# A change to a kernel

A Trainium2 kernel in raw Bass. Each change is traced through the code before it is run; then its result is given, and at the end why.

## The inputs

From the reference program:

~~~python
kernel_name = 'mk_dlrm_tower_d1_rec_r8_2b36f3'
~~~

The reference program's inputs, by name, type and shape:

~~~text
dense_ctx: float32 [2048, 16]
ids: int32 [2048, 16]
tbl_0: float32 [1250, 256]
tbl_1: float32 [12500, 256]
tbl_2: float32 [1000, 256]
tbl_3: float32 [12500, 256]
tbl_4: float32 [1250, 256]
tbl_5: float32 [1250, 256]
tbl_6: float32 [12500, 256]
tbl_7: float32 [12500, 256]
tbl_8: float32 [1000, 256]
tbl_9: float32 [12500, 256]
tbl_10: float32 [1250, 256]
tbl_11: float32 [12500, 256]
tbl_12: float32 [1250, 256]
tbl_13: float32 [12500, 256]
tbl_14: float32 [1000, 256]
tbl_15: float32 [1000, 256]
W_top1: float32 [64, 512]
b_top1: float32 [512]
W_top2: float32 [512, 256]
b_top2: float32 [256]
W_top3: float32 [256, 1]
L0_rec_Ws: float32 [3, 16, 256]
L0_rec_bs: float32 [3, 16]
~~~

## The kernel

This version passes the check below. Lines that stand in the diff are not repeated here, as marked.

~~~python
from contextlib import ExitStack
import numpy as np
import concourse.bass as bass
from concourse import mybir
FP32 = mybir.dt.float32
BF16 = mybir.dt.bfloat16
INT32 = mybir.dt.int32
UINT32 = mybir.dt.uint32
ALU = mybir.AluOpType
ACT = mybir.ActivationFunctionType
AX = mybir.AxisListType
VOCABS = [1250, 12500, 1000, 12500, 1250, 1250, 12500, 12500, 1000, 12500, 1250, 12500, 1250, 12500, 1000, 1000]
P = 128
BATCH = 2048
F = 16
E = 256
EC = E // P
ROWS = P // F
TILES = BATCH // ROWS
PAIR = 2
STEPS = TILES // PAIR
GROUPS = BATCH // P
PER = STEPS // GROUPS
TILES_G = PAIR * PER
BLOCKS = PAIR * EC * ROWS
WRAP = F + F // 2
SHIFTS = F // 2
PAIRS = SHIFTS * F + F // 2
SUM_COLS = PAIR * PAIRS
POOL_BLOCKS = 2
VECTOR_BLOCKS = BLOCKS - POOL_BLOCKS
J = 4
R = P // J
G4 = F // 4
DENSE = 16
HID1, HID2 = 512, 256
H1, H2 = HID1 // P, HID2 // P
EMB_RING = 8
# ... lines 39 to 65 stand in the diff
def at_least(eng, sem, value):
# ... lines 67 to 73 stand in the diff
            return ctx.enter_context(nc.sbuf_tensor(name, shape, dt))
        def ps(name, shape):
            return ctx.enter_context(nc.psum_tensor(name, shape, FP32))
        def sem(name):
            return ctx.enter_context(nc.semaphore(name))
# ... lines 79 to 91 stand in the diff
        ids_sb = sb("ids_sb", [P, TILES], INT32)
        rows_sb = sb("rows_sb", [P, TILES], INT32)
        id_lim = sb("id_lim", [P, 2], INT32)
        id_lim_f = sb("id_lim_f", [P, 2])
        ident_sb = sb("ident_sb", [P, P])
        w_sb = sb("w_sb", [P, EC, 2, 2 * F])
        wp_sb = sb("wp_sb", [P, EC, 2 * F])
        bias_sb = sb("bias_sb", [P, 1])
        bias_in = sb("bias_in", [P, 2 * F])
        parts_sb = sb("parts_sb", [P, 3])
        bias_hi = sb("bias_hi", [P, 2 * F], BF16)
        bias_mid = sb("bias_mid", [P, 2 * F], BF16)
        bias_lo = sb("bias_lo", [P, 2 * F], BF16)
        rest_hi = sb("rest_hi", [P, 2 * F])
        rest_mid = sb("rest_mid", [P, 2 * F])
        bias_part = sb("bias_part", [P, 2, 2 * F])
        bias_wide = sb("bias_wide", [P, 2, F * F], BF16)
        ones_sb = sb("ones_sb", [P, P], BF16)
        own_sb = sb("own_sb", [P, F])
# ... lines 111 to 118 stand in the diff
        h1 = sb("h1", [P, HID1])
# ... lines 120 to 132 stand in the diff
        later_in = sem("later_in")
        top_in = sem("top_in")
        setup = sem("setup")
        rows_ready = sem("rows_ready")
        ones_ready = sem("ones_ready")
        bias_ready = sem("bias_ready")
        gathered = [sem(f"gathered{j}") for j in range(EMB_RING)]
        turned = sem("turned")
        emb_t_ready = sem("emb_t_ready")
        prods_dve = sem("prods_dve")
        prods_other = [sem(f"prods_other{j}") for j in range(PRODS_RING)]
        sums_done = sem("sums_done")
        relu0_ready = sem("relu0_ready")
        own_sum_ready = sem("own_sum_ready")
        z0_ready = sem("z0_ready")
        diag_ready = sem("diag_ready")
        z0_done = sem("z0_done")
        z0_taken = sem("z0_taken")
        proj_done = sem("proj_done")
        proj_ready = sem("proj_ready")
        z_wide_ready = [sem(f"z_wide_ready{k}") for k in range(2)]
        outer_done = sem("outer_done")
        outer_relu = sem("outer_relu")
        fold_done = [sem(f"fold_done{k}") for k in range(2)]
        z_ready = [sem(f"z_ready{k}") for k in range(2)]
        z_t_done = sem("z_t_done")
        h0_ready = sem("h0_ready")
        h1_done = sem("h1_done")
        h1_ready = sem("h1_ready")
        h2_done = sem("h2_done")
        h2_ready = sem("h2_ready")
        y_done = sem("y_done")
        y_ready = sem("y_ready")
# ... lines 166 to 181 stand in the diff
        def emb_blocks(k):
            return emb_t[:, k % EMB_T_RING, :].rearrange("p (n w) -> p n w", w=WRAP)
        def prod_blocks(k):
            return prods[:, k % PRODS_RING, :].rearrange("p (n k) -> p n k", k=PAIRS)
        def multiply(eng, k, b0, b1, own, done):
            x = emb_blocks(k)[:, b0:b1, :]
            step = [list(d) for d in x.ap]
            shifted = bass.AP(x.tensor, x.offset + 1, [step[0], step[1], [1, SHIFTS - 1], [1, F]])
            every = own.rearrange("p n (u f) -> p n u f", u=1).broadcast_to([P, b1 - b0, SHIFTS - 1, F])
            out = prod_blocks(k)[:, b0:b1, F:SHIFTS * F].rearrange("p n (s f) -> p n s f", f=F)
            eng.tensor_tensor(out, every, shifted, ALU.mult).then_inc(done, 1)
        block = ctx.enter_context(nc.Block())
        @block.sync
        def _(sp):
            sp.dma_start(ids_sb[:], ids_t).then_inc(ids_in, 16)
            sp.dma_start(id_lim[:], id_limits).then_inc(ids_in, 16)
            sp.dma_start(ident_sb[:], ident).then_inc(consts_in, 16)
            sp.dma_start(w_sb[:], w_cols).then_inc(consts_in, 16)
            sp.dma_start(bias_sb[:], biases).then_inc(consts_in, 16)
            sp.dma_start(bias_in[:], bias_rows).then_inc(bias_in_done, 16)
            sp.dma_start(parts_sb[:], bias_parts).then_inc(bias_in_done, 16)
            sp.dma_start(wp_sb[:], w_proj).then_inc(later_in, 16)
            sp.dma_start(own_sb[:], own_field).then_inc(later_in, 16)
            sp.dma_start(row_sb[:], row_mask).then_inc(later_in, 16)
# ... lines 206 to 212 stand in the diff
            sp.dma_start(b_cols[:, 0:H1], b_cols1).then_inc(top_in, 16)
            sp.dma_start(b_cols[:, H1:], b_cols2).then_inc(top_in, 16)
            sp.wait_ge(y_ready, GROUPS)
            sp.dma_start(y_out, y_sb[:]).then_inc(y_stored, 16)
            sp.wait_ge(y_stored, 16)
        @block.gpsimd
        def _(pool):
            nc.gpsimd.memset(ones_sb[:], 1.0).then_inc(ones_ready, 1)
            pool.wait_ge(rows_ready, 1)
            def gather(k, t):
                if k < STEPS:
                    if t == 0:
                        at_least(pool, turned, k - EMB_RING + 1)
                    rows = rows_sb[:, PAIR * k + t:PAIR * k + t + 1].bitcast(UINT32)
                    nc.gpsimd.indirect_dma_start(
                        out=emb[:, k % EMB_RING, t * E:(t + 1) * E], out_offset=None, in_=tables,
                        in_offset=bass.IndirectOffsetOnAxis(ap=rows, axis=0)).then_inc(gathered[k % EMB_RING], 16)
            def half_shift(k):
                if k < STEPS:
                    pool.wait_ge(emb_t_ready, 2 * (k + 1))
                    at_least(pool, sums_done, k - PRODS_RING + 1)
                    x = emb_blocks(k)
                    nc.gpsimd.tensor_tensor(prod_blocks(k)[:, :, SHIFTS * F:], x[:, :, 0:SHIFTS], x[:, :, SHIFTS:F],
                                            ALU.mult).then_inc(prods_other[k % PRODS_RING], 1)
            def last_blocks(k):
                if k < STEPS:
                    multiply(nc.gpsimd, k, VECTOR_BLOCKS, BLOCKS, emb_blocks(k)[:, VECTOR_BLOCKS:, 0:F],
                             prods_other[k % PRODS_RING])
            def z0_spread(g):
                pool.wait_ge(z0_ready, g + 1)
                at_least(pool, z0_done, g)
                z = z0_rows[:, g % 2, :].rearrange("p (q j u) -> p j q u", j=J, u=1).broadcast_to([P, J, G4, ROWS])
                m = row_sb[:].rearrange("p (a b r) -> p a b r", a=1, b=1).broadcast_to([P, J, G4, ROWS])
                nc.gpsimd.tensor_tensor(z0_diag[:].rearrange("p (j q r) -> p j q r", j=J, q=G4), z, m,
                                        ALU.mult).then_inc(diag_ready, 1)
            def z_spread(k, g):
# ... lines 249 to 255 stand in the diff
                                        ALU.mult).then_inc(z_wide_ready[k], 1)
            for k in range(LEAD):
                for t in range(PAIR):
                    gather(k, t)
            pool.wait_ge(later_in, N_LATER * 16)
            for slot in range(-1, LAST_SLOT + 1):
                gather(slot + 1 + LEAD, 0)
                half_shift(slot + 1)
                gather(slot + 1 + LEAD, 1)
                last_blocks(slot + 1)
                if (g := group_at(slot, Z0_DIAG)) is not None:
                    z0_spread(g)
                for k in range(2):
                    if (g := group_at(slot, Z_BUILD[k])) is not None:
                        z_spread(k, g)
        @block.vector
        def _(dve):
            dve.wait_ge(ids_in, 2 * 16)
            nc.vector.tensor_copy(id_lim_f[:], id_lim[:]).then_inc(setup, 1)
            dve.wait_ge(setup, 1)
            nc.vector.tensor_scalar(rows_sb[:], ids_sb[:], 0.0, id_lim_f[:, 0:1], ALU.max, ALU.min).then_inc(setup, 1)
            dve.wait_ge(setup, 2)
            nc.vector.tensor_scalar(rows_sb[:], rows_sb[:], id_lim_f[:, 1:2], None, ALU.add).then_inc(rows_ready, 1)
            dve.wait_ge(bias_in_done, N_BIAS * 16)
            nc.vector.tensor_copy(bias_hi[:], bias_in[:]).then_inc(setup, 1)
            dve.wait_ge(setup, 3)
            nc.vector.tensor_tensor(rest_hi[:], bias_in[:], bias_hi[:], ALU.subtract).then_inc(setup, 1)
            dve.wait_ge(setup, 4)
            nc.vector.tensor_copy(bias_mid[:], rest_hi[:]).then_inc(setup, 1)
            dve.wait_ge(setup, 5)
            nc.vector.tensor_tensor(rest_mid[:], rest_hi[:], bias_mid[:], ALU.subtract).then_inc(setup, 1)
            dve.wait_ge(setup, 6)
            nc.vector.tensor_copy(bias_lo[:], rest_mid[:]).then_inc(setup, 1)
            dve.wait_ge(setup, 7)
            nc.vector.tensor_scalar(bias_part[:, 0, :], bias_hi[:], parts_sb[:, 0:1], None, ALU.mult).then_inc(setup, 1)
            dve.wait_ge(setup, 8)
            nc.vector.scalar_tensor_tensor(out=bias_part[:, 1, :], in0=bias_mid[:], scalar=parts_sb[:, 1:2],
                                           in1=bias_part[:, 0, :], op0=ALU.mult, op1=ALU.add).then_inc(setup, 1)
            dve.wait_ge(setup, 9)
            nc.vector.scalar_tensor_tensor(out=rest_mid[:], in0=bias_lo[:], scalar=parts_sb[:, 2:3],
                                           in1=bias_part[:, 1, :], op0=ALU.mult, op1=ALU.add).then_inc(setup, 1)
            dve.wait_ge(setup, 10)
            b = rest_mid[:].rearrange("p (k u o) -> p k u o", k=2, u=1).broadcast_to([P, 2, F, F])
            nc.vector.tensor_copy(bias_wide[:].rearrange("p k (f o) -> p k f o", o=F), b).then_inc(bias_ready, 1)
            def products(k):
                if k < STEPS:
                    dve.wait_ge(emb_t_ready, 2 * (k + 1))
                    at_least(dve, sums_done, k - PRODS_RING + 1)
                    own = turn_ps[:, k % 2, :].rearrange("p (n f) -> p n f", f=F)[:, 0:VECTOR_BLOCKS, :]
                    multiply(nc.vector, k, 0, VECTOR_BLOCKS, own, prods_dve)
            def finish0(g):
                dve.wait_ge(relu0_ready, 3 * PER * (g + 1))
                nc.vector.tensor_reduce(own_sum[:], own0[:, g % 2, :, :], AX.X, ALU.add).then_inc(own_sum_ready, 1)
                dve.wait_ge(own_sum_ready, g + 1)
                at_least(dve, diag_ready, g - 1)
                nc.vector.scalar_tensor_tensor(out=z0_rows[:, g % 2, :], in0=pair_sum[:, g % 2, :], scalar=2.0,
                                               in1=own_sum[:], op0=ALU.mult, op1=ALU.add).then_inc(z0_ready, 1)
            def turn_proj(g):
                dve.wait_ge(proj_done, g + 1)
# ... lines 315 to 325 stand in the diff
                if (g := group_at(slot, Z0_FIN)) is not None:
                    finish0(g)
                if (g := group_at(slot, TURN_P)) is not None:
                    turn_proj(g)
                for k in range(2):
                    if (g := group_at(slot, REDUCE[k])) is not None:
                        reduce_fields(k, g)
        @block.scalar
        def _(act):
            act.wait_ge(consts_in, N_CONSTS * 16)
            nc.scalar.activation(h1[:, 0:1], bias_sb[:], ACT.Relu)
            def take_turned(k):
                if k < STEPS:
                    act.wait_ge(turned, k + 1)
                    old = k - EMB_T_RING
                    at_least(act, sums_done, old + 1)
                    at_least(act, proj_done, old // PER + 1)
                    src = turn_ps[:, k % 2, :].rearrange("p (n f) -> p n f", f=F)
                    out = emb_blocks(k)
                    nc.scalar.copy(out[:, :, 0:F], src).then_inc(emb_t_ready, 1)
                    nc.scalar.copy(out[:, :, F:WRAP], src[:, :, 0:F // 2]).then_inc(emb_t_ready, 1)
            def squares(k):
                if k < STEPS:
                    act.wait_ge(emb_t_ready, 2 * (k + 1))
                    at_least(act, sums_done, k - PRODS_RING + 1)
                    nc.scalar.square(prod_blocks(k)[:, :, 0:F], emb_blocks(k)[:, :, 0:F]).then_inc(prods_other[k % PRODS_RING], 1)
            def relu_pairs(k):
                if k < STEPS:
                    g, i = divmod(k, PER)
                    act.wait_ge(sums_done, k + 1)
# ... lines 356 to 364 stand in the diff
                act.wait_ge(outer_done, ROUND_NO[k, g, q] + 1)
# ... lines 366 to 393 stand in the diff
                squares(k)
            for slot in range(LAST_SLOT + 1):
                if slot == HIDDEN1 - 2:
# ... lines 397 to 408 stand in the diff
            pe.wait_ge(consts_in, N_CONSTS * 16)
            def wait_gathered(k):
# ... lines 411 to 425 stand in the diff
                                                   ident_sb[:])
                    last.then_inc(turned, 1)
            def sum_pairs(k):
# ... lines 429 to 435 stand in the diff
                    for c in range(EC):
                        for odd in range(2):
# ... lines 438 to 478 stand in the diff
                y = proj_b[:, g % PT_RING, :].rearrange("p (f k o) -> p k f o", f=F, k=2)
                for h in range(HALF_G):
                    for j in range(J):
                        last = nc.tensor.matmul(outer_ps[:, j, h * F * F:(h + 1) * F * F],
                                                z_wide[j * R:(j + 1) * R, k, q * HALF_G + h, :],
# ... lines 484 to 519 stand in the diff
            for slot in range(LAST_SLOT + 1):
                if slot == PROJ:
                    pe.wait_ge(later_in, N_LATER * 16)
                    pe.wait_ge(ones_ready, 1)
                    pe.wait_ge(bias_ready, 1)
                if slot == HIDDEN1 - 2:
                    pe.wait_ge(top_in, N_TOP * 16)
                turn(slot + 2)
# ... lines 528 to 542 stand in the diff
    in_32 = np.arange(P) % R
    return dict(
        id_limits=np.tile(np.stack([np.array(VOCABS) - 1, np.cumsum([0] + VOCABS[:-1])], axis=1).astype(np.int32), (ROWS, 1)),
        ident=np.eye(P, dtype=np.float32),
        bias_parts=(in_32[:, None] == np.arange(3)[None, :]).astype(np.float32),
        own_field=(field_of[:, None] == np.arange(F)[None, :]).astype(np.float32),
        row_mask=(row_of[:, None] == np.arange(ROWS)[None, :]).astype(np.float32),
        sample_mask=(in_32[:, None] == np.arange(R)[None, :]).astype(np.float32),
        fold_sel=(np.arange(P)[:, None] // 4 == np.arange(R)[None, :]).astype(np.float32))
def kernel(**inputs):
    import concourse.bacc as bacc
    from concourse.bass_utils import run_bass_kernel_spmd
    x = {name: np.asarray(a) for name, a in inputs.items()}
    ids = x["ids"].reshape(GROUPS, J, G4, ROWS, F).transpose(3, 4, 0, 2, 1).reshape(P, TILES)
    w = x["L0_rec_Ws"].reshape(3, F, EC, P).transpose(3, 0, 2, 1)
    w_cols = np.zeros((P, EC, 2, 2 * F), w.dtype)
    w_cols[:, :, 0, :F] = w[:, 0]
    w_cols[:, :, 1, F:] = w[:, 0]
    b = x["L0_rec_bs"]
    const = shape_constants()
    arrays = {
        "tables": np.concatenate([x[f"tbl_{i}"] for i in range(F)], axis=0),
        "ids_t": ids, "id_limits": const["id_limits"], "ident": const["ident"],
        "w_cols": w_cols, "biases": np.tile(b[0].reshape(F, 1), (ROWS, 1)),
# ... lines 567 to 574 stand in the diff
    arrays = {name: np.ascontiguousarray(a) for name, a in arrays.items()}
    nc = bacc.Bacc("TRN2", target_bir_lowering=False, num_devices=1)
    args = [nc.dram_tensor(name, a.shape, mybir.dt.from_np(a.dtype), kind="ExternalInput").ap() for name, a in arrays.items()]
    y = nc.dram_tensor("y", (1, BATCH), FP32, kind="ExternalOutput").ap()
    build(nc, *args, y)
    r = run_bass_kernel_spmd(nc, [arrays], core_ids=[0])
    return r.results[0]["y"].reshape(BATCH, 1)
~~~

## The check

Each version is built for the chip and then run in the instruction-level simulator with its race detector on. The run must end, and the outputs must be finite and agree with the reference within bounds. A version can fail by a data race, a semaphore race, a deadlock, NaN or inf, wrong values, a read of memory that it has not written, or a refusal by the build. The simulator fills memory that was never written with NaN and refuses most reads of bytes that still belong to an earlier tile.

## Change 1, to the kernel above

~~~diff
--- before.py
+++ after.py
@@ -39,27 +39,24 @@
 EMB_T_RING = 16
 PRODS_RING = 3
 PT_RING = 2
-CAT_RING = 2
 LEAD = 4
 HALF_G = 2
 TURNS = G4 // HALF_G
-PROJ, Z0_FIN, TURN_P, Z0_DIAG, Z0_SUM = 10, 9, 11, 9, 10
-Z_BUILD = (11, 15)
+PROJ, Z0_FIN, TURN_P, Z0_DIAG, Z0_SUM = 11, 9, 13, 9, 10
+Z_BUILD = (11, 16)
 ROUNDS = (12, 16)
-FOLD = (14, 19)
-REDUCE = (15, 20)
+FOLD = (14, 18)
+REDUCE = (16, 20)
 Z_T, HIDDEN1, HIDDEN2, OUTPUT = 21, 23, (25, 28), 31
 LAST_SLOT = PER * (GROUPS - 1) + OUTPUT
 ROUND_ORDER = sorted((PER * g + ROUNDS[k] + q, k, g, q) for g in range(GROUPS) for k in range(2) for q in range(TURNS))
 ROUND_NO = {(k, g, q): n for n, (_, k, g, q) in enumerate(ROUND_ORDER)}
 ROUND_AT = {s: (k, g, q) for s, k, g, q in ROUND_ORDER}
-WIDE_ORDER = sorted([(PER * g + at, what, g) for g in range(GROUPS) for what, at in
-                     (("proj", PROJ), ("fold0", FOLD[0]), ("fold1", FOLD[1]), ("hidden1", HIDDEN1))])
-WIDE_AT = {s: (what, g) for s, what, g in WIDE_ORDER}
-WIDE_BEFORE = {(b[1], b[2]): (a[1], a[2]) for a, b in zip(WIDE_ORDER, WIDE_ORDER[1:])}
 SIDE_ORDER = sorted([(PER * g + at, what, g) for g in range(GROUPS) for what, at in
                      (("z0", Z0_SUM), ("z_t", Z_T), ("h2a", HIDDEN2[0]), ("h2b", HIDDEN2[1]), ("y", OUTPUT))])
 SIDE_AT = {s: (what, g) for s, what, g in SIDE_ORDER}
+CAT = 3 * F + DENSE
+PROJ_BANK, FOLD_BANK, H1_BANK = 0, (0, 1), 2
 def group_at(slot, offset):
     g, rest = divmod(slot - offset, PER)
     return g if rest == 0 and 0 <= g < GROUPS else None
@@ -67,7 +64,7 @@
     if value > 0:
         eng.wait_ge(sem, value)
 def build(nc, tables, ids_t, id_limits, ident, w_cols, biases, bias_rows, bias_parts, w_proj, own_field, row_mask,
-          sample_mask, fold_sel, dense_t, w_top1, b_cols1, w_top2, b_cols2, w_top3, y_out):
+          sample_mask, fold_sel, dense_b, w_top1, b_cols1, w_top2, b_cols2, w_top3, y_out):
     ctx = ExitStack()
     with ctx:
         def sb(name, shape, dt=FP32):
@@ -79,13 +76,13 @@
         emb = sb("emb", [P, EMB_RING, PAIR * E])
         emb_t = sb("emb_t", [P, EMB_T_RING, BLOCKS * WRAP])
         prods = sb("prods", [P, PRODS_RING, BLOCKS * PAIRS])
-        relu0 = sb("relu0", [P, PAIR, PAIRS - F])
+        relu0 = sb("relu0", [P, 2, PAIR, PAIRS - F])
         pair_sum = sb("pair_sum", [P, 2, TILES_G])
         own0 = sb("own0", [P, 2, TILES_G, F])
         own_sum = sb("own_sum", [P, TILES_G])
         z0_rows = sb("z0_rows", [P, 2, TILES_G])
         z0_diag = sb("z0_diag", [P, P])
-        z_cat = sb("z_cat", [P, CAT_RING, 3 * F])
+        z_cat = sb("z_cat", [P, GROUPS, CAT])
         z_wide = sb("z_wide", [P, 2, G4, R * 4])
         proj_b = sb("proj_b", [P, PT_RING, F * 2 * F])
         relu_k = sb("relu_k", [P, 2, TURNS, J, HALF_G, F * F])
@@ -111,8 +108,8 @@
         row_sb = sb("row_sb", [P, ROWS])
         sample_sb = sb("sample_sb", [P, R])
         fold_sb = sb("fold_sb", [P, R])
-        h0 = sb("h0", [3 * F + DENSE, BATCH])
-        w1_sb = sb("w1_sb", [3 * F + DENSE, HID1])
+        h0 = sb("h0", [P, 2, P])
+        w1_sb = sb("w1_sb", [2 * CAT, HID1])
         w2_sb = sb("w2_sb", [P, H1, HID2])
         w3_sb = sb("w3_sb", [P, H2])
         b_cols = sb("b_cols", [P, H1 + H2])
@@ -120,13 +117,9 @@
         h2 = sb("h2", [P, HID2])
         y_sb = sb("y_sb", [1, BATCH])
         turn_ps = ps("turn_ps", [P, 2, PAIR * E])
-        sum_ps = ps("sum_ps", [P, 512])
+        sum_ps = ps("sum_ps", [P, 2, 512])
         outer_ps = ps("outer_ps", [P, J, 512])
-        wide_ps = ps("wide_ps", [P, 512])
-        z0_ps = sum_ps[:, SUM_COLS:SUM_COLS + F]
-        z_t_ps = sum_ps[0:3 * F, SUM_COLS + F:SUM_COLS + F + P]
-        h2_ps = sum_ps[:, SUM_COLS + F:SUM_COLS + F + P]
-        y_ps = sum_ps[0:1, SUM_COLS + F:SUM_COLS + F + P]
+        SIDE = slice(SUM_COLS + F, SUM_COLS + F + P)
         ids_in = sem("ids_in")
         consts_in = sem("consts_in")
         bias_in_done = sem("bias_in_done")
@@ -166,16 +159,10 @@
         y_stored = sem("y_stored")
         N_CONSTS, N_BIAS, N_LATER, N_TOP = 3, 2, 5, 6
         N_OTHER = 3
-        def wait_wide(eng, what, g):
-            if (what, g) in WIDE_BEFORE:
-                kind, n = WIDE_BEFORE[what, g]
-                done, count = {"proj": (proj_ready, n + 1), "fold0": (z_ready[0], n + 1), "fold1": (z_ready[1], n + 1),
-                               "hidden1": (h1_ready, H1 * (n + 1))}[kind]
-                eng.wait_ge(done, count)
         def wait_side(eng, slot):
-            before = [(kind, n) for at, kind, n in SIDE_ORDER if at <= slot]
-            if before:
-                kind, n = before[-1]
+            earlier = [(kind, n) for at, kind, n in SIDE_ORDER if at <= slot and (slot - at) % 2 == 0]
+            if earlier:
+                kind, n = earlier[-1]
                 done, count = {"z0": (z0_taken, n + 1), "z_t": (h0_ready, n + 1), "h2a": (h2_ready, H2 * n + 1),
                                "h2b": (h2_ready, H2 * n + 2), "y": (y_ready, n + 1)}[kind]
                 eng.wait_ge(done, count)
@@ -206,7 +193,7 @@
             sp.dma_start(sample_sb[:], sample_mask).then_inc(later_in, 16)
             sp.dma_start(fold_sb[:], fold_sel).then_inc(later_in, 16)
             sp.wait_ge(gathered[2], PAIR * 16)
-            sp.dma_start(h0[3 * F:, :], dense_t).then_inc(top_in, 16)
+            sp.dma_start(z_cat[:, :, 3 * F:], dense_b).then_inc(top_in, 16)
             sp.dma_start(w1_sb[:], w_top1).then_inc(top_in, 16)
             sp.dma_start(w2_sb[:], w_top2).then_inc(top_in, 16)
             sp.dma_start(w3_sb[:], w_top3).then_inc(top_in, 16)
@@ -249,7 +236,7 @@
                 pool.wait_ge(z0_taken if k == 0 else z_ready[0], g + 1)
                 if g > 0:
                     pool.wait_ge(outer_done, ROUND_NO[k, g - 1, TURNS - 1] + 1)
-                z = z_cat[:, g % CAT_RING, k * F:(k + 1) * F].rearrange("p (q u a) -> p q u a", q=G4, u=1)
+                z = z_cat[:, g, k * F:(k + 1) * F].rearrange("p (q u a) -> p q u a", q=G4, u=1)
                 m = sample_sb[:].rearrange("p (q r a) -> p q r a", q=1, a=1)
                 nc.gpsimd.tensor_tensor(z_wide[:, k, :, :].rearrange("p q (r a) -> p q r a", a=4),
                                         z.broadcast_to([P, G4, R, 4]), m.broadcast_to([P, G4, R, 4]),
@@ -315,11 +302,11 @@
                 if g >= PT_RING:
                     dve.wait_ge(outer_done, ROUND_NO[1, g - PT_RING, TURNS - 1] + 1)
                 nc.vector.transpose(proj_b[:, g % PT_RING, :].rearrange("p (f m) -> p f m", f=F),
-                                    wide_ps[:].rearrange("p (s f) -> p f s", f=F)).then_inc(proj_ready, 1)
+                                    outer_ps[:, PROJ_BANK, :].rearrange("p (s f) -> p f s", f=F)).then_inc(proj_ready, 1)
             def reduce_fields(k, g):
                 dve.wait_ge(fold_done[k], g + 1)
-                nc.vector.tensor_reduce(z_cat[:, g % CAT_RING, (k + 1) * F:(k + 2) * F],
-                                        wide_ps[:, 0:F * F].rearrange("p (f o) -> p o f", o=F),
+                nc.vector.tensor_reduce(z_cat[:, g, (k + 1) * F:(k + 2) * F],
+                                        outer_ps[:, FOLD_BANK[k], 0:F * F].rearrange("p (f o) -> p o f", o=F),
                                         AX.X, ALU.add).then_inc(z_ready[k], 1)
             for slot in range(LAST_SLOT + 1):
                 products(slot)
@@ -356,9 +343,9 @@
                     if i == 0:
                         at_least(act, z0_ready, g - 1)
                     for t in range(PAIR):
-                        nc.scalar.activation(relu0[:, t, :], sum_ps[:, t * PAIRS + F:(t + 1) * PAIRS], ACT.Relu, bias=bias_sb[:, 0:1],
+                        nc.scalar.activation(relu0[:, k % 2, t, :], sum_ps[:, k % 2, t * PAIRS + F:(t + 1) * PAIRS], ACT.Relu, bias=bias_sb[:, 0:1],
                                              accum_out=pair_sum[:, g % 2, PAIR * i + t:PAIR * i + t + 1]).then_inc(relu0_ready, 1)
-                    own = sum_ps[:, 0:SUM_COLS].rearrange("p (t k) -> p t k", k=PAIRS)[:, :, 0:F]
+                    own = sum_ps[:, k % 2, 0:SUM_COLS].rearrange("p (t k) -> p t k", k=PAIRS)[:, :, 0:F]
                     nc.scalar.activation(own0[:, g % 2, PAIR * i:PAIR * (i + 1), :], own, ACT.Relu,
                                          bias=bias_sb[:, 0:1]).then_inc(relu0_ready, 1)
             def relu_round(k, g, q):
@@ -366,28 +353,29 @@
                 at_least(act, fold_done[k], g)
                 nc.scalar.activation(relu_k[:, k, q, :, :, :].rearrange("p j h n -> p (j h n)"),
                                      outer_ps[:].rearrange("p j n -> p (j n)"), ACT.Relu).then_inc(outer_relu, 1)
-            def take_side(what, g):
+            def take_side(slot, what, g):
                 if what == "z0":
                     act.wait_ge(z0_done, g + 1)
-                    at_least(act, z_t_done, g - CAT_RING + 1)
-                    nc.scalar.copy(z_cat[:, g % CAT_RING, 0:F], z0_ps).then_inc(z0_taken, 1)
+                    nc.scalar.copy(z_cat[:, g, 0:F], sum_ps[:, slot % 2, SUM_COLS:SUM_COLS + F]).then_inc(z0_taken, 1)
                 elif what == "z_t":
                     act.wait_ge(z_t_done, g + 1)
-                    nc.scalar.copy(h0[0:3 * F, g * P:(g + 1) * P], z_t_ps).then_inc(h0_ready, 1)
+                    at_least(act, h1_done, g - 1)
+                    nc.scalar.copy(h0[:, g % 2, :], sum_ps[:, slot % 2, SIDE]).then_inc(h0_ready, 1)
                 elif what in ("h2a", "h2b"):
                     i = 0 if what == "h2a" else 1
                     act.wait_ge(h2_done, H2 * g + i + 1)
                     at_least(act, y_done, g)
-                    nc.scalar.activation(h2[:, i * P:(i + 1) * P], h2_ps, ACT.Relu,
+                    nc.scalar.activation(h2[:, i * P:(i + 1) * P], sum_ps[:, slot % 2, SIDE], ACT.Relu,
                                          bias=b_cols[:, H1 + i:H1 + i + 1]).then_inc(h2_ready, 1)
                 else:
                     act.wait_ge(y_done, g + 1)
-                    nc.scalar.copy(y_sb[:, g * P:(g + 1) * P], y_ps).then_inc(y_ready, 1)
+                    nc.scalar.copy(y_sb[:, g * P:(g + 1) * P], sum_ps[0:1, slot % 2, SIDE]).then_inc(y_ready, 1)
             def relu_hidden1(g):
                 act.wait_ge(h1_done, g + 1)
                 at_least(act, h2_done, H2 * g)
                 for i in range(H1):
-                    nc.scalar.activation(h1[:, i * P:(i + 1) * P], wide_ps[:, i * P:(i + 1) * P], ACT.Relu,
+                    src = outer_ps[:, H1_BANK + i % 2, i // 2 * P:(i // 2 + 1) * P]
+                    nc.scalar.activation(h1[:, i * P:(i + 1) * P], src, ACT.Relu,
                                          bias=b_cols[:, i:i + 1]).then_inc(h1_ready, 1)
             for k in range(2):
                 take_turned(k)
@@ -397,12 +385,12 @@
                     act.wait_ge(top_in, N_TOP * 16)
                 if slot - 1 in ROUND_AT:
                     relu_round(*ROUND_AT[slot - 1])
-                take_turned(slot + 2)
                 if (g := group_at(slot - 1, HIDDEN1)) is not None:
                     relu_hidden1(g)
+                take_turned(slot + 2)
                 relu_pairs(slot)
                 if slot in SIDE_AT:
-                    take_side(*SIDE_AT[slot])
+                    take_side(slot, *SIDE_AT[slot])
                 squares(slot + 2)
         @block.tensor
         def _(pe):
@@ -411,15 +399,15 @@
                 if k < STEPS:
                     pe.wait_ge(gathered[k % EMB_RING], PAIR * 16 * (k // EMB_RING + 1))
             def wait_sums_read(slot):
-                at_least(pe, relu0_ready, 3 * min(slot, STEPS))
+                at_least(pe, relu0_ready, 3 * min(slot - 1, STEPS - (slot - STEPS) % 2))
             def turn(k):
                 if k < STEPS:
                     if k < 2:
                         wait_gathered(k)
                     at_least(pe, prods_dve, k - 1)
                     for i in range(PAIR * EC):
-                        if i == 2 and k - 3 in SIDE_AT:
-                            wait_side(pe, k - 3)
+                        if i == 2 and k - 4 in SIDE_AT:
+                            wait_side(pe, k - 4)
                         if i == 3:
                             wait_sums_read(k - 2)
                         last = nc.tensor.transpose(turn_ps[:, k % 2, i * P:(i + 1) * P], emb[:, k % EMB_RING, i * P:(i + 1) * P],
@@ -429,7 +417,7 @@
                 if k < STEPS:
                     if k >= STEPS - 2:
                         pe.wait_ge(prods_dve, k + 1)
-                        wait_side(pe, k - 1)
+                        wait_side(pe, k - 2)
                         wait_sums_read(k)
                     pe.wait_ge(prods_other[k % PRODS_RING], N_OTHER * (k // PRODS_RING + 1))
                     x = prods[:, k % PRODS_RING, :].rearrange("p (t c r k) -> p c r t k", t=PAIR, c=EC, r=ROWS)
@@ -438,41 +426,51 @@
                             for s in range(ROWS // 2):
                                 if (c, odd, s) == (1, 1, 2):
                                     wait_gathered(k + 3)
-                                if (c, odd, s) == (1, 1, 3) and k in WIDE_AT:
-                                    wait_wide(pe, *WIDE_AT[k])
-                                last = nc.tensor.matmul(sum_ps[s * 2 * F:(s + 1) * 2 * F, 0:SUM_COLS], w_sb[:, c, odd, :],
+                                if (c, odd, s) == (1, 1, 3) and (g := group_at(k, PROJ)) is not None and g > 0:
+                                    pe.wait_ge(outer_relu, ROUND_NO[1, g - 1, TURNS - 1] + 1)
+                                last = nc.tensor.matmul(sum_ps[s * 2 * F:(s + 1) * 2 * F, k % 2, 0:SUM_COLS], w_sb[:, c, odd, :],
                                                         x[:, c, 2 * s + odd, :, :], start=c == 0 and odd == 0,
                                                         stop=c == EC - 1 and odd == 1)
                     last.then_inc(sums_done, 1)
             def side(slot, what, g):
                 if slot >= STEPS - 2:
                     wait_sums_read(slot)
-                    wait_side(pe, slot - 1)
+                    wait_side(pe, slot - 2)
                 if what == "z0":
                     pe.wait_ge(diag_ready, g + 1)
-                    nc.tensor.matmul(z0_ps, z0_diag[:], own_sb[:], start=True, stop=True).then_inc(z0_done, 1)
+                    nc.tensor.matmul(sum_ps[:, slot % 2, SUM_COLS:SUM_COLS + F], z0_diag[:], own_sb[:],
+                                     start=True, stop=True).then_inc(z0_done, 1)
                 elif what == "z_t":
                     pe.wait_ge(z_ready[1], g + 1)
-                    nc.tensor.matmul(z_t_ps, z_cat[:, g % CAT_RING, :], ident_sb[:], start=True, stop=True).then_inc(z_t_done, 1)
+                    for half in range(2):
+                        last = nc.tensor.matmul(sum_ps[half * CAT:(half + 1) * CAT, slot % 2, SIDE], z_cat[:, g, :], ident_sb[:],
+                                                start=True, stop=True)
+                    last.then_inc(z_t_done, 1)
                 elif what in ("h2a", "h2b"):
                     i = 0 if what == "h2a" else 1
                     pe.wait_ge(h1_ready, H1 * (g + 1))
                     for a in range(H1):
-                        last = nc.tensor.matmul(h2_ps, w2_sb[:, a, i * P:(i + 1) * P], h1[:, a * P:(a + 1) * P],
+                        last = nc.tensor.matmul(sum_ps[:, slot % 2, SIDE], w2_sb[:, a, i * P:(i + 1) * P], h1[:, a * P:(a + 1) * P],
                                                 start=a == 0, stop=a == H1 - 1)
                     last.then_inc(h2_done, 1)
                 else:
                     pe.wait_ge(h2_ready, H2 * (g + 1))
                     for i in range(H2):
-                        last = nc.tensor.matmul(y_ps, w3_sb[:, i:i + 1], h2[:, i * P:(i + 1) * P], start=i == 0, stop=i == H2 - 1)
+                        last = nc.tensor.matmul(sum_ps[0:1, slot % 2, SIDE], w3_sb[:, i:i + 1], h2[:, i * P:(i + 1) * P],
+                                                start=i == 0, stop=i == H2 - 1)
                     last.then_inc(y_done, 1)
             def outer_round(k, g, q):
-                at_least(pe, outer_relu, ROUND_NO[k, g, q])
+                if q > 0:
+                    pe.wait_ge(outer_relu, ROUND_NO[k, g, q])
                 b = bias_wide[:, k, :].rearrange("p (h n) -> p h n", h=1).broadcast_to([P, HALF_G, F * F])
                 for j in range(J):
-                    if q == 0 and j == 1:
-                        pe.wait_ge(proj_ready, g + 1)
-                    if q == 0 and j == 2:
+                    if q == 0 and j == 0:
+                        pe.wait_ge(proj_ready if k == 0 else z_ready[0], g + 1)
+                    if q == 0 and j == 1 and k == 0:
+                        at_least(pe, z_ready[1], g)
+                    if q == 0 and j == 2 and k == 1:
+                        at_least(pe, h1_ready, H1 * g)
+                    if q == 0 and j == 3:
                         pe.wait_ge(z_wide_ready[k], g + 1)
                     nc.tensor.matmul(outer_ps[:, j, :], ones_sb[j * R:(j + 1) * R, :], b[j * R:(j + 1) * R, :, :],
                                      start=True, stop=False)
@@ -484,36 +482,30 @@
                                                 y[j * R:(j + 1) * R, k, :, :], start=False, stop=h == HALF_G - 1)
                 last.then_inc(outer_done, 1)
             def project(g):
+                if g > 0 and PER * g + PROJ >= STEPS:
+                    pe.wait_ge(outer_relu, ROUND_NO[1, g - 1, TURNS - 1] + 1)
                 pe.wait_ge(emb_t_ready, 2 * PER * (g + 1))
                 x = emb_t[:, g % 2 * PER:(g % 2 + 1) * PER, :].rearrange("p (q a) (t c r w) -> p a t c q r w",
                                                                          a=2, t=PAIR, c=EC, r=ROWS)
                 for c in range(EC):
                     for j in range(J):
-                        last = nc.tensor.matmul(wide_ps[j * R:(j + 1) * R, :], wp_sb[:, c, :],
+                        last = nc.tensor.matmul(outer_ps[j * R:(j + 1) * R, PROJ_BANK, :], wp_sb[:, c, :],
                                                 x[:, j // 2, j % 2, c, :, :, 0:F], start=c == 0, stop=c == EC - 1)
                 last.then_inc(proj_done, 1)
             def fold(k, g):
                 pe.wait_ge(outer_relu, ROUND_NO[k, g, TURNS - 1] + 1)
                 for q in range(G4):
                     for j in range(J):
-                        last = nc.tensor.matmul(wide_ps[j * R:(j + 1) * R, 0:F * F], fold_sb[:],
+                        last = nc.tensor.matmul(outer_ps[j * R:(j + 1) * R, FOLD_BANK[k], 0:F * F], fold_sb[:],
                                                 relu_k[:, k, q // HALF_G, j, q % HALF_G, :], start=q == 0, stop=q == G4 - 1)
                 last.then_inc(fold_done[k], 1)
             def hidden1(g):
                 pe.wait_ge(h0_ready, g + 1)
                 for i in range(H1):
-                    last = nc.tensor.matmul(wide_ps[:, i * P:(i + 1) * P], w1_sb[:, i * P:(i + 1) * P], h0[:, g * P:(g + 1) * P],
-                                            start=True, stop=True)
+                    rows = slice(i % 2 * CAT, (i % 2 + 1) * CAT)
+                    last = nc.tensor.matmul(outer_ps[:, H1_BANK + i % 2, i // 2 * P:(i // 2 + 1) * P], w1_sb[rows, i * P:(i + 1) * P],
+                                            h0[rows, g % 2, :], start=True, stop=True)
                 last.then_inc(h1_done, 1)
-            def wide(what, g):
-                if what == "proj":
-                    project(g)
-                elif what == "fold0":
-                    fold(0, g)
-                elif what == "fold1":
-                    fold(1, g)
-                else:
-                    hidden1(g)
             turn(0)
             turn(1)
             wait_gathered(2)
@@ -528,15 +520,15 @@
                 if slot in SIDE_AT:
                     side(slot, *SIDE_AT[slot])
                 sum_pairs(slot)
-                if slot >= STEPS and slot in WIDE_AT:
-                    wait_wide(pe, *WIDE_AT[slot])
-                by_32 = slot in WIDE_AT and WIDE_AT[slot][0] in ("proj", "fold0", "fold1")
-                if by_32:
-                    wide(*WIDE_AT[slot])
+                if (g := group_at(slot, PROJ)) is not None:
+                    project(g)
+                for k in range(2):
+                    if (g := group_at(slot, FOLD[k])) is not None:
+                        fold(k, g)
                 if slot in ROUND_AT:
                     outer_round(*ROUND_AT[slot])
-                if slot in WIDE_AT and not by_32:
-                    wide(*WIDE_AT[slot])
+                if (g := group_at(slot, HIDDEN1)) is not None:
+                    hidden1(g)
 def shape_constants():
     row_of = np.arange(P) // F
     field_of = np.arange(P) % F
@@ -567,8 +559,8 @@
         "bias_rows": np.tile(b[1:3].reshape(1, 2 * F), (P, 1)), "bias_parts": const["bias_parts"],
         "w_proj": w[:, 1:3].transpose(0, 2, 1, 3).reshape(P, EC, 2 * F),
         "own_field": const["own_field"], "row_mask": const["row_mask"], "sample_mask": const["sample_mask"],
-        "fold_sel": const["fold_sel"], "dense_t": x["dense_ctx"].T,
-        "w_top1": x["W_top1"], "b_cols1": x["b_top1"].reshape(H1, P).T,
+        "fold_sel": const["fold_sel"], "dense_b": x["dense_ctx"].reshape(GROUPS, P, DENSE).transpose(1, 0, 2),
+        "w_top1": np.concatenate([x["W_top1"], x["W_top1"]], axis=0), "b_cols1": x["b_top1"].reshape(H1, P).T,
         "w_top2": x["W_top2"].reshape(H1, P, HID2).transpose(1, 0, 2), "b_cols2": x["b_top2"].reshape(H2, P).T,
         "w_top3": x["W_top3"].reshape(H2, P).T,
     }
~~~

### Trace

1. The diff, hunk by hunk.
 - Constants: the wide/side tables change. PROJ is 11, TURN_P 13, Z_BUILD[1] 16, FOLD (14, 18), REDUCE (16, 20). CAT is 64.
 - Buffers: `relu0` doubled, `z_cat` per group, `h0` [P, 2, P], `w1_sb` 128 rows.
 - PSUM: `sum_ps` takes two banks. `wide_ps` is gone; its uses go to `outer_ps` banks 0, 1 and 2/3.
 - `wait_wide` removed; `wait_side` goes by slot parity.
 - SP: dense context now lands in `z_cat[:, :, 3 * F:]`.
 - Pool and DVE: `z_cat` and `outer_ps` indices only.
 - ACT: `k % 2` and `slot % 2` banks; `relu_hidden1` moves ahead of `take_turned`.
 - PE: waits lag two slots; z_t is written twice; rounds get per-bank waits; hidden1 uses 64-row halves.
 - Host: `dense_b`, stacked `w_top1`.

2. Space and shapes. PSUM is 2 + 2 + 4 = 8 banks, exactly the eight there are. SBUF per partition: `z_cat` 384 to 4096 bytes, `relu0` +960, `h0` 8192 to 1024; it shrinks. SUM_COLS is 272, so SIDE is 288:416, inside 512. `dense_b` is (128, 16, 16), matching `z_cat[:, :, 48:]`, and N_TOP still counts six DMAs.

3. Can PE overwrite a `sum_ps` bank that ACT still reads? Slot s writes bank s%2. `turn(s+2)` waits first: `wait_side(pe, k - 4)` is the side at s-2, and `wait_sums_read(s)` asks 3*(s-1), steps 0 to s-2. At s=10 that is 27, through step 8, the previous user of bank 0. At slot 2 it asks 3, step 0. ACT reads a side only after `relu_pairs(slot)` waited for `sums_done` slot+1, so PE has left that bank and is in the other. Closed while turns run.

4. The tail, where turns stop at slot 125. `sum_pairs(126)` asks min(125, 128) = 125, through step 124; `sum_pairs(127)` asks min(126, 127) = 126, through step 125. Both right. Slot 129 has a side, h2a for g=13, in bank 1. It asks min(128, 128-1) = 127, steps through 126, but bank 1 was last filled by step 127, so 128 is needed. The parity term is the wrong way round. Is the read otherwise ordered?

5. Slot 129 also runs `wait_side(127)`. The last odd side at or before 127 is y for g=12, slot 8*12+31 = 127, so `y_ready` must reach 13. ACT issues that copy after `relu_pairs(127)`. It then waits `h1_ready` for 4*14, incremented in ACT slot 128, later still. The Trainium skill's TensorE page says ScalarE is strict FIFO, and its PSUM page says engine-attached updates fire on completion. The later increments therefore follow the step-127 reads. Slot 130 asks 128, stricter than needed but reachable. Later odd slots come after 129. The weak count is covered.

6. has_written in `sum_ps`. The side's group finishes before `sum_pairs(slot)` opens with `start=c == 0 and odd == 0` in the same bank. The clear removes bits, not the side's data. z_t's two halves write partitions 0-63 and 64-127, separate quadrants, each one complete matmul.

7. `outer_ps` order on PE, per group: proj 11, k0 rounds 12 and 13, fold0 14, hidden1(g-1) 15, k1 rounds 16 and 17, fold1 18, proj(g+1) 19. Bank by bank:
 - proj(g) in bank 0 follows k1 round q=1 of g-1; `outer_relu` for it is awaited in `sum_pairs`, or in `project` for g=15 at slot 131. fold1(g-1) waits for it as well.
 - k0 q=0: j=0 waits `proj_ready`, j=1 waits `z_ready[1]` ≥ g for fold1(g-1). Banks 2 and 3 were released by the same `outer_relu`.
 - fold0 waits `outer_relu` of k0 q=1, which also frees banks 2 and 3 for hidden1(g-1).
 - k1 q=0: j=0 waits `z_ready[0]`, j=2 waits `h1_ready` ≥ 4*g, just hidden1(g-1). For g=0 there was none.
 - hidden1(15) at slot 143 follows fold1(15) at 138.
 The removed q=0 `outer_relu` wait is replaced by the proj or fold0 wait.

8. Row tiles. hidden1 uses rows 0-63 for even i into bank 2 and 64-127 for odd i into bank 3. The PSUM page forbids different row tiles in one bank at once; they are kept apart here. `w1_sb[rows]` and `h0[rows]` share a start partition, and both halves hold the same 64 features, so the product is unchanged.

9. Written before read? `own_sb` is read by z0 at slot 10, while PE now waits `later_in` at slot 11. The z0 side waits `diag_ready`, and Pool waited `later_in` before its slot loop, so the DMA is ordered. `z_t` at slot 21 reads the dense columns; PE waits `top_in` at HIDDEN1 - 2 = 21, before the side. The z0 columns of `z_cat` reach PE through `z0_taken`, Pool and `z_wide_ready[0]`; the others through DVE's `z_ready`.

10. Reuse of `h0`: z_t(g) waits `h1_done` ≥ g-1, so hidden1(g-2) has read slot g%2. `z_cat` is never reused. `proj_b` keeps its `outer_done` wait. `emb_t`: `take_turned(16)` in ACT slot 14 wants `proj_done` 1, done in PE slot 11; k=24 in slot 22 wants proj(1), slot 19.

11. Can the later schedule deadlock? PE slot 12 waits on turn_proj in DVE slot 13, behind `products(13)`. That needs `take_turned(13)`, ACT slot 11, and `turn(13)`, PE slot 11, plus 11 sums; all precede. PE slot 16 waits for DVE slot 16 and Pool slot 16. Pool's `half_shift(17)` needs ACT slot 15 and PE `turn(17)` in slot 15, and its `z_ready[0]` needs fold0 at 14. No cycle.

12. PE slot 20 waits on reduce k1 in DVE slot 20 (fold1 at 18) and DVE slot 21, whose `products(21)` needs ACT slot 19. In ACT slot 24 `relu_hidden1` needs only PE slot 23, and that hidden1 needs ACT slot 21. PE slot 24 reaches j=2 after that. The chain always points backward.

13. Forecast: every new PSUM owner is handed over by a wait, and no read lacks a writer. The riskiest access is h2a at slot 129 in bank 1, whose sums count is one step short; `wait_side(pe, slot - 2)` with `y_ready` 13 closes it. The version should pass.

Verdict before the run: it passes the check (chance of passing: 86 in 100).

### Result

The version passed the check. It also gave the right result on a Trainium2 chip.

## Why change 1 passed

A near version failed with a data race:

~~~text
PsumBankConflict: PSUM bank conflict (core 0): Activation READ(outer_ps) and the earlier PE WRITE(outer_ps) both use PSUM bank 4, partitions 0-31, and nothing orders them: the earlier instruction is PE instruction #4099 and engine Activation is only synchronized with PE instructions through #4097.
Prior Instruction I-9168 :  PE Matmult wait:S[emb_t_ready]>=256 out=[dt.float32@outer_ps_set:[[2048, 32], [1, 512]]] in=[dt.float32@emb_t_set+6144:[[12288, 128], [1536, 4], [24, 8], [1, 16]], dt.float32@wp_sb_set:[[64, 128], [1, 32]]] start_tensor_calc=True stop_tensor_calc=False tile_size=(128, 32) tile_position=(0, 0) 
[cut]
~~~

From that version to this one:

~~~diff
--- before.py
+++ after.py
@@ -43,9 +43,9 @@
 HALF_G = 2
 TURNS = G4 // HALF_G
-PROJ, Z0_FIN, TURN_P, Z0_DIAG, Z0_SUM = 10, 9, 11, 9, 10
-Z_BUILD = (11, 15)
+PROJ, Z0_FIN, TURN_P, Z0_DIAG, Z0_SUM = 11, 9, 13, 9, 10
+Z_BUILD = (11, 16)
 ROUNDS = (12, 16)
-FOLD = (14, 19)
-REDUCE = (15, 20)
+FOLD = (14, 18)
+REDUCE = (16, 20)
 Z_T, HIDDEN1, HIDDEN2, OUTPUT = 21, 23, (25, 28), 31
 LAST_SLOT = PER * (GROUPS - 1) + OUTPUT
@@ -386,7 +386,7 @@
                 if slot - 1 in ROUND_AT:
                     relu_round(*ROUND_AT[slot - 1])
-                take_turned(slot + 2)
                 if (g := group_at(slot - 1, HIDDEN1)) is not None:
                     relu_hidden1(g)
+                take_turned(slot + 2)
                 relu_pairs(slot)
                 if slot in SIDE_AT:
@@ -483,4 +483,6 @@
                 last.then_inc(outer_done, 1)
             def project(g):
+                if g > 0 and PER * g + PROJ >= STEPS:
+                    pe.wait_ge(outer_relu, ROUND_NO[1, g - 1, TURNS - 1] + 1)
                 pe.wait_ge(emb_t_ready, 2 * PER * (g + 1))
                 x = emb_t[:, g % 2 * PER:(g % 2 + 1) * PER, :].rearrange("p (q a) (t c r w) -> p a t c q r w",
~~~

The weakest place is bank 0 of `outer_ps` in the tail. `project(g)` writes `outer_ps[j * R:(j + 1) * R, PROJ_BANK, :]` where `relu_round(1, g - 1, TURNS - 1)` has just read. For most groups the guard sits inside `sum_pairs`, under `if k < STEPS`. With STEPS = 128 and PER = 8, only g=15 is projected after that code has stopped.

The near version projected it at 8*15 + 10 = 130, straight after the second k=1 round of g=14 at slot 129, and before fold1 at 131. Its message shows this write: `wait:S[emb_t_ready]>=256` is 2*8*16, so g=15; bank 4 is `outer_ps` bank 0 after two banks each for `turn_ps` and `sum_ps`. The reader is likely `relu_round(1, 14, 1)`: the message does not name its round.

Here `if g > 0 and PER * g + PROJ >= STEPS:` adds the missing `outer_relu` wait at slot 131. The new FOLD also puts fold1(14) at 130, which waits for the same count, so with `PROJ` at 11 either wait would order the pair (each alone: not run). With `PROJ` still at 10 the new FOLD would not, because `project(15)` stands before `fold(1, 14)` in slot 130. The deciding rule is the PSUM page's: two engines on one bank and quadrant need a semaphore between them, as the message also says.

The trace in hindsight. Step 7 decided it: it found the `outer_relu` wait "in `project` for g=15 at slot 131" and added that fold1(g-1) waits for it as well. Recounted, 120 + 11 = 131 and 112 + 18 = 130, both right.

No step that carried the verdict proved false. Step 1's "the wide/side tables change" is wrong for the side table: the WIDE tables are removed, while `SIDE_ORDER` and `SIDE_AT` stay as they were. Step 13 ranked slot 129 as riskiest, while the near version broke in the place that step 7 had closed. Step 4's short count is real (127 asked, 128 needed), and step 5's cover through `y_ready` 13 and `h1_ready` 56 recounts. The pass settles the doubt on deadlock in steps 11 and 12 for this schedule, and the chip run gave the right result.

To carry over. When a wait for a shared PSUM bank is placed inside a loop body that stops at a step limit, list the writers whose slot lies past that limit and find the wait that orders each of them after the bank's last reader.
